# A change to a kernel

A Trainium2 kernel in raw Bass. Each change is traced through the code before it is run; then its result is given, and at the end why.

## The inputs

From the reference program:

~~~python
kernel_name = 'mk_xattn_ffn_d2_seqx_r8_8733a9'
~~~

The reference program's inputs, by name, type and shape:

~~~text
x: float32 [8, 128, 128]
ctx_1024: float32 [8, 128, 128]
L0_xattn_wqg: float32 [128]
L0_xattn_bqg: float32 [128]
L0_xattn_wkg: float32 [128]
L0_xattn_bkg: float32 [128]
L0_xattn_wvg: float32 [128]
L0_xattn_bvg: float32 [128]
L0_xattn_wql: float32 [128]
L0_xattn_bql: float32 [128]
L0_xattn_wkl: float32 [128]
L0_xattn_bkl: float32 [128]
L0_xattn_wvl: float32 [128]
L0_xattn_bvl: float32 [128]
L0_xattn_wp: float32 [128]
L0_xattn_bp: float32 [128]
L0_ffn_sim_matrix: float32 [128, 16]
L0_ffn_gates: float32 [16]
L0_ffn_q_proj: float32 [16, 128, 64]
L0_ffn_k_proj: float32 [16, 128, 64]
L0_ffn_v_proj: float32 [16, 128, 64]
L0_ffn_o_proj: float32 [16, 64, 128]
L1_xattn_Wk: float32 [128, 128]
L1_xattn_bk: float32 [128]
L1_xattn_Wq: float32 [128, 128]
L1_xattn_bq: float32 [128]
L1_xattn_Wc: float32 [128, 128]
L1_xattn_bc: float32 [128]
L1_ffn_Wg: float32 [128, 8]
L1_ffn_W1: float32 [8, 128, 176]
L1_ffn_W2: float32 [8, 128, 176]
L1_ffn_W3: float32 [8, 176, 128]
L1_ffn_Ws1: float32 [128, 352]
L1_ffn_Ws2: float32 [128, 352]
L1_ffn_Ws3: float32 [352, 128]
~~~

## The kernel

This version passes the check below. Parts that the changes do not touch are left out, as marked.

~~~python
import math
from contextlib import ExitStack
import concourse.bass as bass
from concourse import mybir
F32 = mybir.dt.float32
F32R = mybir.dt.float32r
BF16 = mybir.dt.bfloat16
I32 = mybir.dt.int32
ALU = mybir.AluOpType
ACT = mybir.ActivationFunctionType
AX = mybir.AxisListType
NB = 8
T = 128
C = 128
H0, D0 = 4, 32
E0, HD = 16, 64
H1, D1 = 16, 8
E1, HID = 8, 176
HS = 2 * HID
HALF = NB // 2
EPS = 1e-5
NEG = -1e30
RUP = HS + E1 * HID
NSHARED = HS // 128
NROUTED = E1 * HID // 128
NCH = NSHARED + NROUTED + 1
S0_SCALE = C ** -0.5
A_SCALE = HD ** -0.5
S1_SCALE = D1 ** -0.5
Q3 = 4 * NB + 3
NU = 2 * NB
F4 = Q3 + 23
LAST = F4 + 2 * NCH + 4
ON_POOL = 2 * NCH - 2
WQG, BQG, WQL, BQL, WVG, BVG, WVL, BVL, WP = range(9)
R_BP, R_BC, R_BK, R_BQ = range(4)
def bc(ap, axis, n):
    a = ap.unsqueeze(axis)
    shape = list(a.shape)
    shape[axis] = n
    return a.to_broadcast(shape)
def build(nc, x_d, ctx_d, ctxT_d, cols_d, rows_d, kv_d, wattn_d, wqkv_d, wo_d, wa_d, wb_d, wdn_d, wg_d, out_d):
    starts, ends = {}, {}
    with ExitStack() as ctx:
        def sb(name, shape, dt=F32):
            t = ctx.enter_context(nc.sbuf_tensor(name, shape, dt))
            ends[name] = nc.sbuf_base
            starts[name] = nc.sbuf_base - math.prod(shape[1:]) * mybir.dt.size(dt)
            return t
        def over(name, shape, dt, under, skip=0):
            at = starts[under] + skip
            assert at + math.prod(shape[1:]) * mybir.dt.size(dt) <= ends[under]
            return nc.alloc_sbuf_tensor_at(name, shape, dt, offset=at)
        def sem(name):
            return ctx.enter_context(nc.semaphore(name))
# ... lines 56 to 79 left out
        part8 = sb("part8", [128, E1])
        part4 = sb("part4", [128, 4])
        sel4 = sb("sel4", [128, 4, 128], F32R)
        sel = sb("sel", [128, E0, 128], BF16)
        sel2 = sb("sel2", [128, E0 // 2, 2, HD], BF16)
        selw = sb("selw", [128, E1, HID], BF16)
        st = sb("st", [128, 4, NB, 6])
        mv = sb("mv", [128, 4, NB, 2])
        ve = sb("ve", [128, 4, NB])
        rstd = sb("rstd", [128, 4, NB])
        hn = sb("hn", [128, NB])
        rhn = sb("rhn", [128, NB])
        xna = sb("xna", [T, NB, C])
        xnb = sb("xnb", [T, NB, C])
        xn2T = sb("xn2T", [C, NB, T])
        xn4T = xn2T[:, :, :].rearrange("p b t -> p (b t)")
        kw = sb("kw", [C, 2, 2, HALF, D0])
        kb = sb("kb", [C, 2, D0])
        cm = sb("cm", [C, 2, 2 * HALF])
        cs = sb("cs", [C, 2, 2 * HALF])
        sim2 = sb("sim2", [C, E0])
        simn = sb("simn", [C, E0])
        sgate = sb("sgate", [128, E0])
        lg = sb("lg", [T, NB, E0])
        ga = sb("ga", [T, NB, E0])
        f1 = sb("f1", [T, NB, E0])
        f2 = sb("f2", [T, NB, E0])
        gv = sb("gv", [T, 6, NB])
        gin = sb("gin", [T, NB, E0])
        gex = sb("gex", [T, NB, E0])
        rw = sb("rw", [T, NB, E0])
        parts = sb("parts", [T, NB, 128], BF16)
        rwT = sb("rwT", [128, NB, T], BF16)
        wparts = sb("wparts", [T, NB, 128], BF16)
        wT = sb("wT", [128, NB * T], BF16)
        hm = sb("hm", [C, 2, E0, T])
        qk = sb("qk", [T, 2, 2 * HD])
        v2 = sb("v2", [T, 2, 2, HD])
        qkT = sb("qkT", [HD, 2, 2, T])
        s2 = sb("s2", [T, 2, T])
        mx2 = sb("mx2", [T, NB])
        nmx2 = sb("nmx2", [T, NB])
        den2 = sb("den2", [T, NB])
        rden2 = sb("rden2", [T, NB])
        pn = sb("pn", [T, 2, T])
        pT2 = sb("pT2", [T, 2, T])
        aT = sb("aT", [2 * HD, 2, T])
        m16 = sb("m16", [128, E0])
        mixT = sb("mixT", [2 * HD, E0 // 2, T])
        qf = sb("qf", [T, C])
        qsp = sb("qsp", [T, 16, 4, D1])
        ks = sb("ks", [128, NB, 4, T], F32R)
        qs = sb("qs", [128, NB, 4, T], F32R)
        xn3T = sb("xn3T", [C, T])
        vm = sb("vm", [T, 2, H1, 32])
        ksp = sb("ksp", [T, NB * H1, 4, D1])
        exT = sb("exT", [T, 2, 4, 4 * T])
        negm = sb("negm", [T, 2, 4, 4])
        msp = sb("msp", [T, 4, 32])
        mT = sb("mT", [128, 2, T], F32R)
        ysb = sb("ysb", [128, 4, T])
        ry = sb("ry", [T, H1])
        yq = sb("yq", [T, H1, D1])
        yT = sb("yT", [C, 2, T])
        vT = exT[:, 0, :, :].rearrange("p a n -> p (a n)").rearrange("p (v n) -> p v n", v=2)
        bd = exT[:, 1, :, :].rearrange("p a n -> p (a n)").rearrange("p (f v i n) -> p f v i n", f=2, v=2, i=HALF)
        early = hm[:, 1, :, :].rearrange("p e t -> p (e t)")
        sc = early[:, 0:512].rearrange("p (f v i e) -> p f v i e", f=2, v=2, i=HALF)
        sc2 = early[:, 512:1024].rearrange("p (f v i e) -> p f v i e", f=2, v=2, i=HALF)
        ff = hm[:, :, :, :].rearrange("p a e t -> p (a e t)").rearrange("p (k n) -> p k n", n=4 * T)
        gated, hid = ff[:, 0:2, :], ff[:, 2:4, :]
        outT = xna[:, :, :].rearrange("p b c -> p (b c)").rearrange("p (h n) -> p h n", h=2)
        x4hi = over("x4hi", [C, NB * T], F32R, "wqkv")
        x4lo = over("x4lo", [C, NB * T], F32R, "wqkv", 4 * NB * T)
        walo = over("walo", [C, RUP], F32R, "wa")
        wblo = over("wblo", [C, RUP], F32R, "wb")
        wdlo = over("wdlo", [128, NCH, C], F32R, "wdn")
        wparts_up = ks[:, :, :, :].rearrange("p b g t -> p (b g t)")
        wahi, wbhi = wparts_up[:, 0:RUP], wparts_up[:, RUP:2 * RUP]
        wdhi = over("wdhi", [128, NCH, C], F32R, "ksp")
        hparts = qs[:, :, :, :].rearrange("p b g t -> p (b g t)").rearrange("p (k n) -> p k n", n=4 * T)
        hhi, hlo = hparts[:, 0:3, :], hparts[:, 3:6, :]
        psum = ctx.enter_context(nc.psum_tensor("psum", [128, 8, 512], F32))
        PB = [psum[:, i, :] for i in (0, 4, 1, 5, 2, 6, 7, 3)]
        score_pair, turned_pair = psum[:, 0:2, :], psum[:, 2:4, :]
        ld_x = [sem(f"ld_x{i}") for i in range(2)]
        ld_ctx = [sem(f"ld_ctx{i}") for i in range(2)]
        ld_vec = sem("ld_vec")
        ld_ctxT = sem("ld_ctxT")
        ld_attn = sem("ld_attn")
        ld_qkv = sem("ld_qkv")
        ld_o = sem("ld_o")
        ld_up = sem("ld_up")
        ld_dn = sem("ld_dn")
        c_id = sem("c_id"); c_ones = sem("c_ones"); c_pool = sem("c_pool"); pool_step = sem("pool_step")
        c_part = sem("c_part"); c_sel = sem("c_sel")
        zeroed = sem("zeroed")
        dve_step = sem("dve_step")
        ve_ready = sem("ve_ready"); rstd_ready = sem("rstd_ready")
        hn_ready = sem("hn_ready"); rhn_ready = sem("rhn_ready")
        k1_used = sem("k1_used"); s_used = sem("s_used"); x1_ready = sem("x1_ready"); lg_used = sem("lg_used")
        x2_ready = sem("x2_ready"); klo_ready = sem("klo_ready"); khi_ready = sem("khi_ready"); x3_ready = sem("x3_ready"); xbc_ready = sem("xbc_ready")
        nmx_ready = sem("nmx_ready"); mixw_ready = sem("mixw_ready")
        k1_ready = sem("k1_ready"); sim2_ready = sem("sim2_ready"); simsum_ready = sem("simsum_ready")
        ssq_ready = sem("ssq_ready"); simr_ready = sem("simr_ready"); simn_ready = sem("simn_ready")
        egate_ready = sem("egate_ready"); vT_ready = sem("vT_ready")
        xn1_ready = sem("xn1_ready"); s_ready = sem("s_ready"); sc_ready = sem("sc_ready"); sce_ready = sem("sce_ready")
        bd_ready = sem("bd_ready"); att_ready = sem("att_ready")
        xn2_ready = sem("xn2_ready"); xn2T_ps = sem("xn2T_ps"); xn2T_ready = sem("xn2T_ready")
        lg_ps = sem("lg_ps"); gin_ready = sem("gin_ready"); gex_ready = sem("gex_ready")
        parts_ready = sem("parts_ready"); rwT_ps = sem("rwT_ps"); rwT_ready = sem("rwT_ready")
        rb_ready = sem("rb_ready"); hm_ready = sem("hm_ready"); qkv_done = sem("qkv_done")
        qk_ready = sem("qk_ready"); qkT_ps = sem("qkT_ps"); qkT_ready = sem("qkT_ready")
        s2_ps = sem("s2_ps"); s2_ready = sem("s2_ready"); p2_ready = sem("p2_ready"); pn_ready = sem("pn_ready")
        pT2_ps = sem("pT2_ps"); pT2_ready = sem("pT2_ready"); aT_ps = sem("aT_ps"); aT_ready = sem("aT_ready")
        mix_ready = sem("mix_ready"); o_ready = sem("o_ready")
        kp_ready = sem("kp_ready"); ksp_ready = sem("ksp_ready"); ksT_ps = sem("ksT_ps"); ks_ready = sem("ks_ready")
        xn3_ready = sem("xn3_ready"); xn3T_ps = sem("xn3T_ps"); xn3T_ready = sem("xn3T_ready")
        qp_ready = sem("qp_ready"); qsp_ready = sem("qsp_ready"); qsT_ps = sem("qsT_ps"); qs_ready = sem("qs_ready")
        vm_ready = sem("vm_ready")
        s3_ready = sem("s3_ready"); mx3_ready = sem("mx3_ready"); msp_ready = sem("msp_ready")
        mT_ps = sem("mT_ps"); mT_ready = sem("mT_ready"); sT_ready = sem("sT_ready"); ex_ready = sem("ex_ready")
        pv_done = sem("pv_done"); y_ready = sem("y_ready"); z_ps = sem("z_ps"); z_used = sem("z_used"); yT_ps = sem("yT_ps")
        yT_ready = sem("yT_ready"); c_ready = sem("c_ready")
        xn4_ready = sem("xn4_ready"); xn4T_ps = sem("xn4T_ps"); xn4T_ready = sem("xn4T_ready")
        rt_ps = sem("rt_ps"); rt_used = sem("rt_used"); rin_ready = sem("rin_ready"); rex_ready = sem("rex_ready")
        wparts_ready = sem("wparts_ready"); wT_ps = sem("wT_ps"); wT_ready = sem("wT_ready")
        up_ready = sem("up_ready"); gated_ready = sem("gated_ready"); prod_ready = sem("prod_ready")
        hid_ready = sem("hid_ready"); hhi_ready = sem("hhi_ready"); hlo_ready = sem("hlo_ready")
        x4hi_ready = sem("x4hi_ready"); x4lo_ready = sem("x4lo_ready")
        whi_ready = sem("whi_ready"); wlo_ready = sem("wlo_ready"); wdlo_ready = sem("wdlo_ready"); down_done = sem("down_done")
        out_ready = sem("out_ready"); stored = sem("stored")
        def bs(hf):
            return slice(HALF * hf, HALF * hf + HALF)
        def head_rows(h):
            return slice(D0 * h, D0 * h + D0)
        def chunk_rows(ch):
            return min(128, RUP - 128 * ch)
        def is_routed(k):
            return NSHARED <= k % NCH < NSHARED + NROUTED
        def n_routed(k):
            return NROUTED * (k // NCH) + min(max(k % NCH + 1 - NSHARED, 0), NROUTED)
        def routed_chunk(r):
            return (r - 1) // NROUTED * NCH + NSHARED + (r - 1) % NROUTED
        def tail(hf):
            return Q3 + 2 * (HALF * hf + HALF - 1) + 10
        def quarter(j):
            return slice(32 * j, 32 * j + 32)
        def score_bank(j):
            return 2 * (j % 2)
        def turned_score_bank(j):
            return 4 + 3 * (j % 2)
        def key_bank(hf):
            return 0 if hf else 5
        def turned_key_bank(b):
            return (6, 7, 7, 3, 7, 3, 7, 3)[b]
        def keys_of(hf):
            return slice(HALF * H1 * hf, HALF * H1 * hf + HALF * H1)
        def query_bank(b):
            return 7 if b < HALF else 6
        def router_bank(hf):
            return 5 if hf else 6
        def weights_in(hf):
            return tail(hf) + 9
        def b_read(eng, k):
            if is_routed(k):
                eng.wait_ge(prod_ready, n_routed(k))
            else:
                eng.wait_ge(hid_ready, k + 1)
# ... lines 249 to 273 left out
            def link(ins):
                steps[0] += 1
                ins.then_inc(pool_step, 1)
                pool.wait_ge(pool_step, steps[0])
# ... lines 278 to 282 left out
            def power(dst, src, signal):
                nc.gpsimd.tensor_tensor(dst, src, m16[:, 0:src.shape[1]], ALU.pow).then_inc(signal, 1)
            def rstd_of(n, k, b0, b1):
                pool.wait_ge(ve_ready, n)
                power(rstd[:, k, b0:b1], ve[:, k, b0:b1], rstd_ready)
# ... lines 288 to 305 left out
            def fill_vm(b):
                if b >= 2:
                    pool.wait_ge(pv_done, b - 1)
                nc.gpsimd.tensor_copy(vm[:, b % 2, :, 0:D1], cx[:, b, :].rearrange("p (h i) -> p h i", i=D1)).then_inc(vm_ready, 1)
            def add_bc(b):
                pool.wait_ge(xn3_ready, b + 1)
                nc.gpsimd.tensor_tensor(xr[:, b, :], xr[:, b, :], rows[:, R_BC, :], ALU.add).then_inc(xbc_ready, 1)
# ... lines 313 to 319 left out
            def low_part(dst, src, hi):
                return nc.gpsimd.tensor_tensor(dst, src, hi.bitcast(F32), ALU.subtract)
            def split_x4(hf):
                cols4 = slice(512 * hf, 512 * hf + 512)
                pool.wait_ge(x4hi_ready, hf + 1)
                low_part(x4lo[:, cols4], xn4T[:, cols4], x4hi[:, cols4]).then_inc(x4lo_ready, 1)
            def split_up(ch):
                c = slice(128 * ch, 128 * ch + chunk_rows(ch))
                pool.wait_ge(whi_ready, ch + 1)
                low_part(walo[:, c], wa[:, c], wahi[:, c])
                low_part(wblo[:, c], wb[:, c], wbhi[:, c]).then_inc(wlo_ready, 1)
            def split_hidden(k):
                n = chunk_rows(k % NCH)
                pool.wait_ge(hhi_ready, k + 1)
                if k >= 3:
                    pool.wait_ge(down_done, k - 2)
                low_part(hlo[0:n, k % 3, :], hid[0:n, k % 2, :], hhi[0:n, k % 3, :]).then_inc(hlo_ready, 1)
            for s in range(Q3, LAST):
                for b in range(NB):
                    if s == Q3 + 2 * b + 8:
                        rstd_of(5 + NB + b, 3, b, b + 1)
                    if b >= 2 and s == Q3 + 2 * b + 2:
                        fill_vm(b)
                for hf in range(2):
                    if s == tail(hf):
                        split_x4(hf)
                if 0 <= s - F4 + 3 < NCH:
                    split_up(s - F4 + 3)
                if 0 <= s - F4 - 1 < ON_POOL:
                    split_hidden(s - F4 - 1)
        @block.scalar
        def _(act):
            act.dma_start(colsim[:, :], cols_d).then_inc(ld_vec, 16)
            for h in range(H0):
                act.dma_start(kv[head_rows(h), :, :].rearrange("p v e -> p (v e)"), kv_d[h, :].partition_broadcast(D0)).then_inc(ld_vec, 16)
            act.wait_ge(ld_vec, 16 * 6)
            nc.scalar.activation(sgate[:, :], gates[:, :], ACT.Exp, scale=-1.0).then_inc(egate_ready, 1)
            def scaled_values(v, w, b):
                act.wait_ge(ld_ctxT, 16)
                nc.scalar.activation(vT[:, v, :], cxT[:, :], ACT.Identity, bias=cols[:, b:b + 1],
                                     scale=cols[:, w:w + 1]).then_inc(vT_ready, 1)
            def exp_channels(hf):
                act.wait_ge(sc_ready, hf + 1)
                nc.scalar.activation(sc2[:, hf, :, :, :], sc[:, hf, :, :, :], ACT.Exp, scale=S0_SCALE).then_inc(sce_ready, 1)
            def take_xn2T(hf):
                act.wait_ge(xn2T_ps, hf + 1)
                nc.scalar.activation(xn2T[:, bs(hf), :].rearrange("p b t -> p (b t)"), PB[6 + hf][:, :], ACT.Copy).then_inc(xn2T_ready, 1)
            def gate_exp(hf):
                act.wait_ge(gin_ready, hf + 1)
                nc.scalar.activation(gex[:, 0:HALF, :], gin[:, 0:HALF, :], ACT.Exp).then_inc(gex_ready, 1)
            def take_rwT(hf):
                act.wait_ge(rwT_ps, hf + 1)
                nc.scalar.activation(rwT[:, bs(hf), :].rearrange("p b t -> p (b t)"), PB[7 if hf else 2][:, 0:256].bitcast(BF16), ACT.Copy).then_inc(rwT_ready, 1)
            def high_keys(hf):
                act.wait_ge(kp_ready, hf + 1)
                nc.scalar.activation(ksp[:, keys_of(hf), 0:4:2, :].bitcast(F32R), bc(PB[key_bank(hf)][:, :].rearrange("p (h d) -> p h d", d=D1), 2, 2),
                                     ACT.Copy).then_inc(khi_ready, 1)
            def repeat_low_keys(hf):
                act.wait_ge(klo_ready, hf + 1)
                nc.scalar.activation(ksp[:, keys_of(hf), 3, :], ksp[:, keys_of(hf), 1, :], ACT.Copy).then_inc(ksp_ready, 1)
            def take_ks(b):
                act.wait_ge(ksT_ps, b + 1)
                nc.scalar.activation(ks[:, b, :, :].rearrange("p g t -> p (g t)"), PB[turned_key_bank(b)][:, :], ACT.Copy).then_inc(ks_ready, 1)
            scaled_values(0, WVG, BVG)
            exp_channels(0)
            scaled_values(1, WVL, BVL)
            high_keys(0)
            high_keys(1)
            act.wait_ge(c_part, 1)
            nc.scalar.activation(identb[:, :], ident[:, :], ACT.Copy)
            nc.scalar.activation(sel[:, :, :], bc(part16[:, :], 2, 128), ACT.Copy).then_inc(c_sel, 1)
            repeat_low_keys(0)
            take_ks(0)
            take_ks(1)
            take_xn2T(0)
            exp_channels(1)
            repeat_low_keys(1)
            for b in range(2, NB):
                take_ks(b)
            gate_exp(0)
            take_rwT(0)
            def wide_marks():
                nc.scalar.activation(sel2[:, :, :, :].rearrange("p r j d -> p (r j) d"), bc(part16[:, :], 2, HD), ACT.Copy)
                nc.scalar.activation(selw[:, :, :], bc(part8[:, :], 2, HID), ACT.Copy).then_inc(c_sel, 1)
                nc.scalar.activation(sel4[:, :, :], bc(part4[:, :], 2, 128), ACT.Copy).then_inc(c_sel, 1)
            def take_qkv(b):
                act.wait_ge(qkv_done, 4 * b + 4)
                if b >= 2:
                    act.wait_ge(aT_ps, b - 1)
                bank = PB[0 if b % 2 == 0 else 2]
                nc.scalar.activation(qk[:, b % 2, :], bank[:, 0:2 * HD], ACT.Copy)
                nc.scalar.activation(v2[:, b % 2, :, :], bc(bank[:, 2 * HD:3 * HD], 1, 2), ACT.Copy).then_inc(qk_ready, 1)
            def take_qkT(b):
                act.wait_ge(qkT_ps, b + 1)
                if b >= 2:
                    act.wait_ge(s2_ps, b - 1)
                nc.scalar.activation(qkT[:, b % 2, :, :].rearrange("p a t -> p (a t)"), PB[1][0:HD, 0:2 * T], ACT.Copy).then_inc(qkT_ready, 1)
            def exp2(b):
                act.wait_ge(s2_ready, b + 1)
                act.wait_ge(nmx_ready, b + 1)
                if b >= 2:
                    act.wait_ge(pT2_ps, b - 1)
                nc.scalar.activation(pn[:, b % 2, :], s2[:, b % 2, :], ACT.Exp, bias=nmx2[:, b:b + 1], scale=A_SCALE,
                                     accum_out=den2[:, b:b + 1]).then_inc(p2_ready, 1)
            def take_pT(b):
                act.wait_ge(pT2_ps, b + 1)
                if b >= 2:
                    act.wait_ge(aT_ps, b - 1)
                nc.scalar.activation(pT2[:, b % 2, :], PB[3][:, 0:T], ACT.Copy).then_inc(pT2_ready, 1)
            def take_aT(b):
                act.wait_ge(aT_ps, b + 1)
                if b >= 2:
                    act.wait_ge(mix_ready, 2 * (b - 1))
                nc.scalar.activation(aT[:, b % 2, :], PB[3][:, 0:T], ACT.Copy).then_inc(aT_ready, 1)
            def take_xn3T(b):
                act.wait_ge(xn3T_ps, b + 1)
                if b >= 1:
                    act.wait_ge(qp_ready, b)
                nc.scalar.activation(xn3T[:, :], PB[query_bank(b)][:, 0:T], ACT.Copy).then_inc(xn3T_ready, 1)
            def take_qs(b):
                act.wait_ge(qsT_ps, b + 1)
                nc.scalar.activation(qs[:, b, :, :].rearrange("p g t -> p (g t)"), PB[query_bank(b)][:, :], ACT.Copy).then_inc(qs_ready, 1)
            def exp3(h):
                b, p = h // 2, h % 2
                act.wait_ge(sT_ready, h + 1)
                if b >= 2:
                    act.wait_ge(pv_done, b - 1)
                nc.scalar.activation(exT[:, b % 2, 2 * p:2 * p + 2, :], turned_pair, ACT.Exp).then_inc(ex_ready, 1)
            def take_mT(b):
                act.wait_ge(mT_ps, b + 1)
                if b >= 2:
                    act.wait_ge(sT_ready, 2 * (b - 1))
                nc.scalar.activation(mT[:, b % 2, :], PB[1][:, 0:T], ACT.Copy).then_inc(mT_ready, 1)
            def take_y(b):
                act.wait_ge(pv_done, b + 1)
                if b >= 1:
                    act.wait_ge(z_ps, b)
                nc.scalar.activation(ysb[:, :, :].rearrange("p g t -> p (g t)"), PB[3][:, :], ACT.Copy).then_inc(y_ready, 1)
            def take_yT(b):
                act.wait_ge(yT_ps, b + 1)
                if b >= 2:
                    act.wait_ge(c_ready, b - 1)
                nc.scalar.activation(yT[:, b % 2, :], PB[5][:, 0:T], ACT.Copy).then_inc(yT_ready, 1)
            def take_xn4T(hf):
                act.wait_ge(xn4T_ps, hf + 1)
                nc.scalar.activation(xn4T[:, 512 * hf:512 * hf + 512], PB[router_bank(hf)][:, :], ACT.Copy).then_inc(xn4T_ready, 1)
                act.wait_ge(xn4T_ready, hf + 1)
                nc.scalar.activation(x4hi[:, 512 * hf:512 * hf + 512], xn4T[:, 512 * hf:512 * hf + 512], ACT.Copy).then_inc(x4hi_ready, 1)
            def high_weights(ch):
                n = chunk_rows(ch)
                c = slice(128 * ch, 128 * ch + n)
                if ch == 0:
                    act.wait_ge(ld_up, 48)
                    act.wait_ge(ld_dn, 32)
                    act.wait_ge(ksT_ps, NB)
                    act.wait_ge(sT_ready, NU)
                nc.scalar.activation(wahi[:, c], wa[:, c], ACT.Copy)
                nc.scalar.activation(wbhi[:, c], wb[:, c], ACT.Copy)
                nc.scalar.activation(wdhi[0:n, ch, :], wdn[0:n, ch, :], ACT.Copy).then_inc(whi_ready, 1)
            def high_hidden(k):
                n = chunk_rows(k % NCH)
                act.wait_ge(hid_ready, k + 1)
                if k >= 3:
                    act.wait_ge(down_done, k - 2)
                nc.scalar.activation(hhi[0:n, k % 3, :], hid[0:n, k % 2, :], ACT.Copy).then_inc(hhi_ready, 1)
            def router_exp(hf):
                act.wait_ge(rin_ready, hf + 1)
                nc.scalar.activation(gex[:, 0:HALF, 0:E1], gin[:, 0:HALF, 0:E1], ACT.Exp).then_inc(rex_ready, 1)
            def take_wT(hf):
                act.wait_ge(wT_ps, hf + 1)
                nc.scalar.activation(wT[:, 512 * hf:512 * hf + 512], PB[router_bank(hf)][:, 0:256].bitcast(BF16), ACT.Copy).then_inc(wT_ready, 1)
            def silu(k):
                act.wait_ge(up_ready, k + 1)
                if k >= 2:
                    b_read(act, k - 2)
                n = chunk_rows(k % NCH)
                nc.scalar.activation(gated[0:n, k % 2, :], PB[0 if k % 2 == 0 else 2][0:n, :], ACT.Silu).then_inc(gated_ready, 1)
            def result(hf):
                act.wait_ge(down_done, NCH * (hf + 1))
                nc.scalar.activation(outT[:, hf, :], PB[5 if hf else 6][:, :], ACT.Copy).then_inc(out_ready, 1)
            for s in range(LAST):
                if s - F4 in (NCH + 3, 2 * NCH + 3):
                    result(0 if s - F4 == NCH + 3 else 1)
                if s == 1:
                    wide_marks()
                if s == 4:
                    take_xn2T(1)
                if s == 13:
                    take_rwT(1)
                for b in reversed(range(NB)):
                    if s == 4 * b + 4:
                        take_qkv(b)
                    if s == 4 * b + 5:
                        take_qkT(b)
                    if s == 4 * b + 7:
                        exp2(b)
                    if s == 4 * b + 9:
                        take_pT(b)
                    if s == 4 * b + 10:
                        take_aT(b)
                    if s == 4 * b + 16:
                        take_xn3T(b)
                    if s == 4 * b + 19:
                        take_qs(b)
                if s == 10:
                    gate_exp(1)
                if 0 <= s - Q3 - 3 < NU:
                    exp3(s - Q3 - 3)
                for b in range(NB):
                    if s == Q3 + 2 * b + 5:
                        take_y(b)
                    if s == Q3 + 2 * b + 7:
                        take_yT(b)
                    if s == Q3 + 2 * b + 2:
                        take_mT(b)
                for hf in range(2):
                    if s == tail(hf):
                        take_xn4T(hf)
                    if s == tail(hf) + 5:
                        router_exp(hf)
                    if s == weights_in(hf):
                        take_wT(hf)
                if 0 <= s - F4 + 3 < NCH:
                    high_weights(s - F4 + 3)
                if 0 <= s - F4 < 2 * NCH:
                    silu(s - F4)
                if 0 <= s - F4 - 1 < 2 * NCH:
                    high_hidden(s - F4 - 1)
        @block.vector
        def _(dve):
            steps = [0]
            def link(ins):
                steps[0] += 1
                ins.then_inc(dve_step, 1)
                dve.wait_ge(dve_step, steps[0])
            V = nc.vector
            def stats(k, b0, b1):
                for b in range(b0, b1):
                    ins = V.bn_stats(st[:, k, b, :], xr[:, b, :])
                link(ins)
                for b in range(b0, b1):
                    ins = V.bn_aggr(mv[:, k, b, :], st[:, k, b, :])
                link(ins)
                V.tensor_scalar(ve[:, k, b0:b1], mv[:, k, b0:b1, 1], EPS, None, ALU.add).then_inc(ve_ready, 1)
            def normalise(dst, k, b0, b1, n, signal):
                dve.wait_ge(rstd_ready, n)
                for b in range(b0, b1):
                    ins = V.tensor_scalar(dst[:, b, :], xr[:, b, :], mv[:, k, b, 0:1], rstd[:, k, b:b + 1],
                                          ALU.subtract, ALU.mult)
                ins.then_inc(signal, 1)
            def greatest(l, vi, e, n):
                link(V.tensor_reduce(gv[:, vi, 0:n], l, AX.X, ALU.max))
                link(V.tensor_tensor(ga[:, 0:n, 0:e], l, bc(gv[:, vi, 0:n], 2, e), ALU.is_equal))
            def earliest(f, vi, e, n):
                link(V.tensor_tensor(ga[:, 0:n, 0:e], ga[:, 0:n, 0:e], bc(order[:, E0 - e:E0], 1, n), ALU.mult))
                link(V.tensor_reduce(gv[:, vi, 0:n], ga[:, 0:n, 0:e], AX.X, ALU.max))
                link(V.tensor_tensor(f, ga[:, 0:n, 0:e], bc(gv[:, vi, 0:n], 2, e), ALU.is_equal))
# ... lines 577 to 616 left out
            def sim_norm():
                dve.wait_ge(simsum_ready, 1)
                V.tensor_scalar(sim2[:, :], PB[7][:, 0:E0], 1e-24, None, ALU.max).then_inc(ssq_ready, 1)
            def gate_levels():
                dve.wait_ge(egate_ready, 1)
                link(V.tensor_scalar(sgate[:, :], sgate[:, :], 1.0, None, ALU.add))
                V.reciprocal(sgate[:, :], sgate[:, :])
# ... lines 624 to 657 left out
            def low_keys(hf):
                dve.wait_ge(khi_ready, hf + 1)
                V.tensor_tensor(ksp[:, keys_of(hf), 1, :], PB[key_bank(hf)][:, :].rearrange("p (h d) -> p h d", d=D1),
                                ksp[:, keys_of(hf), 0, :], ALU.subtract).then_inc(klo_ready, 1)
            def channel_softmax(hf):
                w = sc[:, hf, :, :, :].rearrange("p v i e -> p (v i) e")
                e = sc2[:, hf, :, :, :].rearrange("p v i e -> p (v i) e")
                dve.wait_ge(zeroed, 1)
                dve.wait_ge(sce_ready, hf + 1)
                link(V.tensor_reduce(cs[:, hf, :], e, AX.X, ALU.add))
                link(V.reciprocal(cs[:, hf, :], cs[:, hf, :]))
                link(V.scalar_tensor_tensor(out=w, in0=e, scalar=wp2[:, 0:1], in1=bc(cs[:, hf, :], 2, D0), op0=ALU.mult, op1=ALU.mult))
            def turn_heads(hf):
                w = sc[:, hf, :, :, :].rearrange("p v i e -> p (v i) e")
                for h in range(H0):
                    r = head_rows(h)
                    ins = V.transpose(bd[r, hf, :, :, r].rearrange("p v i e -> p (v i) e"), w[r, :, :])
                ins.then_inc(bd_ready, 1)
            def after_channels(hf):
                dve.wait_ge(att_ready, hf + 1)
                x = xr[:, bs(hf), :].rearrange("p b c -> p (b c)")
                V.tensor_tensor(x, x, PB[4 + hf][:, :], ALU.add).then_inc(x1_ready, 1)
                dve.wait_ge(x1_ready, hf + 1)
                stats(1, HALF * hf, HALF * hf + HALF)
            def norms(hf):
                n = hn[:, bs(hf)]
                link(V.tensor_tensor(n, rstd[:, 1, bs(hf)], rstd[:, 1, bs(hf)], ALU.mult))
                link(V.scalar_tensor_tensor(out=n, in0=n, scalar=float(C), in1=mv[:, 1, bs(hf), 1], op0=ALU.mult, op1=ALU.mult))
                V.tensor_scalar(n, n, 1e-24, None, ALU.max).then_inc(hn_ready, 1)
            def gate(hf, step):
                l, g0, mark = lg[:, 0:HALF, :], gv[:, 0, 0:HALF], f1[:, 0:HALF, :]
                if step == 0:
                    dve.wait_ge(lg_ps, hf + 1)
                    dve.wait_ge(rhn_ready, hf + 1)
                    V.tensor_tensor(l, PB[5 if hf else 1][:, 0:HALF * E0].rearrange("p (b e) -> p b e", e=E0),
                                    bc(rhn[:, bs(hf)], 2, E0), ALU.mult).then_inc(lg_used, 1)
                    dve.wait_ge(lg_used, hf + 1)
                    link(V.tensor_tensor(l, l, bc(sgate[:, :], 1, HALF), ALU.subtract))
                two_best(E0, HALF, step)
                if step == 4:
                    link(V.tensor_scalar(gv[:, 1, 0:HALF], g0, 0.0, None, ALU.is_le))
                    link(V.tensor_tensor(mark, mark, bc(gv[:, 1, 0:HALF], 2, E0), ALU.mult))
                    link(V.scalar_tensor_tensor(out=f2[:, 0:HALF, :], in0=l, scalar=0.0, in1=mark, op0=ALU.is_gt, op1=ALU.max))
                    link(V.tensor_scalar(g0, g0, 0.0, None, ALU.max))
                    V.scalar_tensor_tensor(out=gin[:, 0:HALF, :], in0=l, scalar=0.0, in1=bc(g0, 2, E0),
                                           op0=ALU.max, op1=ALU.subtract).then_inc(gin_ready, 1)
                if step == 5:
                    dve.wait_ge(gex_ready, hf + 1)
                    weigh(E0, HALF, f2[:, 0:HALF, :])
                if step == 6:
                    dve.wait_ge(zeroed, 2)
                    three_parts(E0, HALF, parts, HALF * hf).then_inc(parts_ready, 1)
# ... lines 710 to 738 left out
            for step in range(7):
                gate(0, step)
            def scale_hidden(i):
                b, q = i // 4, i % 4
                dve.wait_ge(rb_ready, i + 1)
                if i >= 8:
                    dve.wait_ge(qkv_done, i - 7)
                V.tensor_tensor(hm[:, b % 2, 4 * q:4 * q + 4, :], bc(xn2T[:, b, :], 1, 4),
                                PB[4 if i % 2 == 0 else 6][:, :].rearrange("p (e t) -> p e t", e=4), ALU.mult).then_inc(hm_ready, 1)
            def split(src, dst, hi, lo):
                s4 = bc(src[:, :].rearrange("p (h d) -> p h d", d=D1), 2, 2)
                link(V.tensor_copy(dst[:, :, hi, :].bitcast(F32R), s4))
                return V.tensor_tensor(dst[:, :, lo, :], s4, dst[:, :, hi, :], ALU.subtract)
# ... lines 752 to 764 left out
            def softmax2_norm(b):
                dve.wait_ge(p2_ready, b + 1)
                link(V.reciprocal(rden2[:, b:b + 1], den2[:, b:b + 1]))
                V.tensor_scalar(pn[:, b % 2, :], pn[:, b % 2, :], rden2[:, b:b + 1], None, ALU.mult).then_inc(pn_ready, 1)
            def mix(b, i):
                dve.wait_ge(mixw_ready, 2 * b + i + 1)
                dve.wait_ge(aT_ready, b + 1)
                if b >= 1:
                    dve.wait_ge(o_ready, b)
                V.tensor_tensor(mixT[:, 4 * i:4 * i + 4, :], bc(aT[:, b % 2, :], 1, 4),
                                PB[5][:, :].rearrange("p (r t) -> p r t", r=4), ALU.mult).then_inc(mix_ready, 1)
            def after_mixture(b):
# ... lines 777 to 780 left out
            def softmax3(h):
                b, p = h // 2, h % 2
                dve.wait_ge(s3_ready, h + 1)
                if b >= 2:
                    dve.wait_ge(msp_ready, b - 1)
                V.tensor_reduce(negm[:, b % 2, 2 * p:2 * p + 2, :], score_pair.rearrange("p j (g k) -> p j g k", g=4),
                                AX.X, ALU.max, negate=True).then_inc(mx3_ready, 1)
# ... lines 788 to 802 left out
            def after_attention(b):
                dve.wait_ge(c_ready, b + 1)
                dve.wait_ge(xbc_ready, b + 1)
                V.tensor_tensor(xr[:, b, :], xr[:, b, :], PB[5][:, 0:C], ALU.add).then_inc(x3_ready, 1)
                dve.wait_ge(x3_ready, b + 1)
                stats(3, b, b + 1)
            def route(hf, step):
                if step == 0:
                    dve.wait_ge(rt_ps, hf + 1)
                    V.tensor_copy(lg[:, 0:HALF, 0:E1], PB[router_bank(hf)][:, 0:HALF * E1].rearrange("p (b e) -> p b e", e=E1)).then_inc(rt_used, 1)
                    dve.wait_ge(rt_used, hf + 1)
                two_best(E1, HALF, step)
                if step == 3:
                    V.tensor_tensor(gin[:, 0:HALF, 0:E1], lg[:, 0:HALF, 0:E1], bc(gv[:, 0, 0:HALF], 2, E1), ALU.subtract).then_inc(rin_ready, 1)
            def route_weights(hf, step):
                if step == 0:
                    dve.wait_ge(rex_ready, hf + 1)
                    weigh(E1, HALF, f1[:, 0:HALF, 0:E1])
                if step == 1:
                    dve.wait_ge(zeroed, 3)
                    three_parts(E1, HALF, wparts, HALF * hf).then_inc(wparts_ready, 1)
            def hidden(k):
                ch = k % NCH
                n = chunk_rows(ch)
                bank = PB[7 if k % 2 == 0 else 1][0:n, :]
                dve.wait_ge(gated_ready, k + 1)
                if k >= 2:
                    dve.wait_ge(hlo_ready, k - 1)
                if not is_routed(k):
                    V.tensor_tensor(hid[0:n, k % 2, :], gated[0:n, k % 2, :], bank, ALU.mult).then_inc(hid_ready, 1)
                    return
                V.tensor_tensor(hid[:, k % 2, :], gated[:, k % 2, :], bank, ALU.mult).then_inc(prod_ready, 1)
                dve.wait_ge(prod_ready, n_routed(k))
                V.tensor_tensor(hid[:, k % 2, :], hid[:, k % 2, :], PB[3 if n_routed(k) % 2 == 1 else 4][:, :], ALU.mult).then_inc(hid_ready, 1)
            def low_down(ch):
                n = chunk_rows(ch)
                dve.wait_ge(whi_ready, ch + 1)
                V.tensor_tensor(wdlo[0:n, ch, :], wdn[0:n, ch, :], wdhi[0:n, ch, :].bitcast(F32), ALU.subtract).then_inc(wdlo_ready, 1)
            def low_hidden(k):
                n = chunk_rows(k % NCH)
                dve.wait_ge(hhi_ready, k + 1)
                dve.wait_ge(down_done, k - 2)
                dve.wait_ge(hlo_ready, k)
                V.tensor_tensor(hlo[0:n, k % 3, :], hid[0:n, k % 2, :], hhi[0:n, k % 3, :].bitcast(F32), ALU.subtract).then_inc(hlo_ready, 1)
            scale_hidden(0)
            scale_hidden(1)
            dve.wait_ge(c_pool, 3)
            for s in range(LAST):
                for b in reversed(range(NB)):
                    if s == 4 * b + 7:
                        softmax2_max(b)
                    if s == 4 * b + 8:
                        softmax2_norm(b)
                    if s == 4 * b + 11:
                        mix(b, 0)
                    if s == 4 * b + 12:
                        mix(b, 1)
                    if s == 4 * b + 14:
                        after_mixture(b)
                    if s == 4 * b + 15:
                        normalise(xna, 2, b, b + 1, 5 + b, xn3_ready)
                    if s == 4 * b + 18:
                        split_q(b)
                if s + 2 < 4 * NB:
                    scale_hidden(s + 2)
                if s == 0:
                    channel_softmax(1)
                if s == 1:
                    turn_heads(1)
                if s == 2:
                    after_channels(1)
                if s == 3:
                    normalise(xnb, 1, HALF, NB, 4, xn2_ready)
                    norms(1)
                if 6 <= s < 13:
                    gate(1, s - 6)
                if 0 <= s - Q3 < NU:
                    softmax3(s - Q3)
                for b in range(NB):
                    if s == Q3 + 2 * b + 1:
                        split_m(b)
                    if s == Q3 + 2 * b + 6:
                        divide(b)
                    if s == Q3 + 2 * b + 8:
                        after_attention(b)
                    if s == Q3 + 2 * b + 9:
                        normalise(xnb, 3, b, b + 1, 5 + NB + b, xn4_ready)
                for hf in range(2):
                    if 0 <= s - tail(hf) - 1 < 4:
                        route(hf, s - tail(hf) - 1)
                    if 0 <= s - tail(hf) - 6 < 2:
                        route_weights(hf, s - tail(hf) - 6)
                if 0 <= s - F4 < 2 * NCH:
                    hidden(s - F4)
                if 0 <= s - F4 + 2 < NCH:
                    low_down(s - F4 + 2)
                if ON_POOL <= s - F4 - 1 < 2 * NCH:
                    low_hidden(s - F4 - 1)
        @block.tensor
        def _(pe):
            mm = nc.tensor.matmul
            tr = nc.tensor.transpose
            pe.wait_ge(c_ones, 1)
            def sum_keys(hf):
                pe.wait_ge(ld_ctx[hf], 16)
                for i in range(HALF):
                    b = HALF * hf + i
                    for h in range(H0):
                        r = head_rows(h)
                        last = mm(PB[1 + 2 * hf][r, D0 * i:D0 * i + D0], ones[:, 0:D0], cx[:, b, r], start=True, stop=True)
                last.then_inc(k1_ready, 1)
            def sum_queries(hf):
                pe.wait_ge(xn1_ready, hf + 1)
                for i in range(HALF):
                    b = HALF * hf + i
                    for h in range(H0):
                        r = head_rows(h)
                        mm(PB[2 * hf][r, D0 * i:D0 * i + D0], xna[:, b, r], cx[:, b, r], start=True, stop=True)
                        last = mm(PB[2 * hf][r, HALF * D0 + i:HALF * D0 + i + 1], xna[:, b, r], ones[:, 0:1], start=True, stop=True)
                last.then_inc(s_ready, 1)
            def add_rows(bank, r):
                pe.wait_ge(ld_vec, 16 * 6)
                pe.wait_ge(c_id, 1)
                mm(bank[:, :], ident[:, :], bc(rows[:, r, :], 1, HALF), start=True, stop=False)
            def project_keys(hf):
                if hf == 1:
                    pe.wait_ge(s_used, 1)
                add_rows(PB[key_bank(hf)], R_BK)
                pe.wait_ge(ld_attn, 16)
                pe.wait_ge(ld_ctxT, 16)
                for i in range(HALF):
                    b = HALF * hf + i
                    last = mm(PB[key_bank(hf)][:, C * i:C * i + C], cxT[:, T * b:T * b + T], wattn[:, 0, :], start=False, stop=(i == HALF - 1))
                last.then_inc(kp_ready, 1)
            def turn_keys(b):
                if b == 1:
                    pe.wait_ge(ssq_ready, 1)
                if b == 2:
                    pe.wait_ge(ks_ready, 2)
                if b == 3:
                    pe.wait_ge(k1_used, 2)
                if b >= 4:
# ... lines 945 to 950 left out
            def attend_channels(hf):
                pe.wait_ge(bd_ready, hf + 1)
                for i in range(HALF):
                    b = HALF * hf + i
                    for v in range(2):
                        last = mm(PB[4 + hf][:, C * i:C * i + C], vT[:, v, T * b:T * b + T], bd[:, hf, v, i, :],
                                  start=False, stop=(v == 1 and i == HALF - 1))
                last.then_inc(att_ready, 1)
            def turn_x2(hf):
                pe.wait_ge(ks_ready, 7 if hf else 1)
                pe.wait_ge(xn2_ready, hf + 1)
                for i in range(HALF):
                    last = tr(PB[6 + hf][:, T * i:T * i + T], xnb[:, HALF * hf + i, :], ident[:, :])
                last.then_inc(xn2T_ps, 1)
            def gate_logits(hf):
                if hf:
                    pe.wait_ge(x1_ready, 2)
                else:
                    pe.wait_ge(k1_used, 1)
                pe.wait_ge(xn2T_ready, hf + 1)
                for i in range(HALF):
                    last = mm(PB[5 if hf else 1][:, E0 * i:E0 * i + E0], xn2T[:, HALF * hf + i, :], simn[:, :], start=True, stop=True)
                last.then_inc(lg_ps, 1)
            def turn_rw(hf):
                if hf:
                    pe.wait_ge(xn2T_ready, 2)
                else:
                    pe.wait_ge(s_used, 2)
                pe.wait_ge(parts_ready, hf + 1)
                for i in range(HALF):
                    last = tr(PB[7 if hf else 2][:, 0:256].bitcast(BF16)[:, T * i:T * i + T], parts[:, HALF * hf + i, :], identb[:, :])
                last.then_inc(rwT_ps, 1)
# ... lines 983 to 1004 left out
            def spread(i):
                b, q = i // 4, i % 4
                pe.wait_ge(rwT_ready, b // HALF + 1)
                if i == 0:
                    pe.wait_ge(x1_ready, 1)
                if i == 1:
                    pe.wait_ge(xn2T_ready, 1)
                if i >= 2:
                    pe.wait_ge(hm_ready, i - 1)
                for e in range(4):
                    last = mm(PB[4 if i % 2 == 0 else 6][:, T * e:T * e + T], sel[:, 4 * q + e, :], rwT[:, b, :],
                              start=True, stop=True)
                last.then_inc(rb_ready, 1)
            def project(i):
# ... lines 1019 to 1026 left out
                for e in range(4 * q, 4 * q + 4):
                    last = mm(bank[:, 0:3 * HD], hm[:, b % 2, e, :], wqkv[:, e, :], start=(e == 0), stop=(e == E0 - 1))
                last.then_inc(qkv_done, 1)
            def turn_qk(b):
# ... lines 1031 to 1037 left out
            def scores2(b):
                pe.wait_ge(qkT_ready, b + 1)
                mm(PB[1][:, 0:T], qkT[:, b % 2, 0, :], qkT[:, b % 2, 1, :], start=True, stop=True).then_inc(s2_ps, 1)
# ... lines 1041 to 1047 left out
            def attend2(b):
                pe.wait_ge(pT2_ready, b + 1)
                mm(PB[3][:, 0:T], v2[:, b % 2, :, :].rearrange("p j d -> p (j d)"), pT2[:, b % 2, :], start=True, stop=True).then_inc(aT_ps, 1)
# ... lines 1051 to 1063 left out
            def project_o(b):
# ... lines 1065 to 1067 left out
                for r in range(E0 // 2):
                    last = mm(PB[5][:, 0:C], mixT[:, r, :], wo[:, r, :], start=(r == 0), stop=(r == E0 // 2 - 1))
                last.then_inc(o_ready, 1)
            def turn_x3(b):
# ... lines 1072 to 1079 left out
            def project_q(b):
                pe.wait_ge(xn3T_ready, b + 1)
                mm(PB[query_bank(b)][:, 0:C], xn3T[:, :], wattn[:, 1, :], start=True, stop=True).then_inc(qp_ready, 1)
# ... lines 1083 to 1145 left out
            def project_c(b):
                pe.wait_ge(yT_ready, b + 1)
                mm(PB[5][:, 0:C], yT[:, b % 2, :], wattn[:, 2, :], start=True, stop=True).then_inc(c_ready, 1)
# ... lines 1149 to 1157 left out
            def router(hf):
                pe.wait_ge(xn4T_ready, hf + 1)
                if hf == 0:
                    pe.wait_ge(ld_up, 48)
                for i in range(HALF):
                    b = HALF * hf + i
                    last = mm(PB[router_bank(hf)][:, E1 * i:E1 * i + E1], xn4T[:, T * b:T * b + T], wg[:, :], start=True, stop=True)
                last.then_inc(rt_ps, 1)
            def turn_w(hf):
                pe.wait_ge(rt_used, hf + 1)
                pe.wait_ge(wparts_ready, hf + 1)
                for i in range(HALF):
                    last = tr(PB[router_bank(hf)][:, 0:256].bitcast(BF16)[:, T * i:T * i + T], wparts[:, HALF * hf + i, :], identb[:, :])
                last.then_inc(wT_ps, 1)
            def up(k):
                hf, ch = k // NCH, k % NCH
                n = chunk_rows(ch)
                c0 = 128 * ch
                cols4 = slice(512 * hf, 512 * hf + 512)
                def three(bank, hi, lo):
                    for j, (w, x) in enumerate(((hi, x4hi), (hi, x4lo), (lo, x4hi))):
                        last = mm(bank[0:n, :], w[:, c0:c0 + n], x[:, cols4], start=(j == 0), stop=(j == 2))
                    return last
                if k < 2:
                    pe.wait_ge(mx3_ready, NU)
                    pe.wait_ge(ex_ready, NU)
                    if k == 1:
                        pe.wait_ge(mT_ready, NB)
                else:
                    pe.wait_ge(gated_ready, k - 1)
                    b_read(pe, k - 2)
                pe.wait_ge(x4lo_ready, hf + 1)
                if hf == 0:
                    pe.wait_ge(wlo_ready, ch + 1)
                three(PB[0 if k % 2 == 0 else 2], wahi, walo)
                last = three(PB[7 if k % 2 == 0 else 1], wbhi, wblo)
                if is_routed(k):
                    r = n_routed(k)
                    if r == 1:
                        pe.wait_ge(z_used, NB)
                    if r >= 3:
                        pe.wait_ge(hid_ready, routed_chunk(r - 2) + 1)
                    pe.wait_ge(wT_ready, hf + 1)
                    last = mm(PB[3 if r % 2 == 1 else 4][:, :], selw[:, :, :].rearrange("p e j -> p (e j)")[:, c0 - 128 * NSHARED:c0 - 128 * NSHARED + 128],
                              wT[:, 512 * hf:512 * hf + 512], start=True, stop=True)
                last.then_inc(up_ready, 1)
            def down(k):
                hf, ch = k // NCH, k % NCH
                n = chunk_rows(ch)
                bank = PB[5 if hf else 6]
                pe.wait_ge(hhi_ready, k + 1)
                if ch == 0:
                    pe.wait_ge(wT_ready, hf + 1)
                if hf == 0:
                    pe.wait_ge(wdlo_ready, ch + 1)
                for j, (w, h) in enumerate(((wdhi, hhi), (wdlo, hhi), (wdhi, hlo))):
                    if j == 2:
                        pe.wait_ge(hlo_ready, k + 1)
                    last = mm(bank[:, :], w[0:n, ch, :], h[0:n, k % 3, :], start=(ch == 0 and j == 0), stop=(ch == NCH - 1 and j == 2))
                last.then_inc(down_done, 1)
                if ch == 0:
                    pe.wait_ge(x3_ready, HALF * (hf + 1))
                    for i in range(HALF):
                        mm(bank[:, T * i:T * i + T], xr[:, HALF * hf + i, :], ident[:, :], start=False, stop=False)
            spread(0)
            spread(1)
            for s in range(LAST):
                if s == 2:
                    attend_channels(1)
                if s == 4:
                    turn_x2(1)
                if s == 5:
                    gate_logits(1)
                if s == 13:
                    turn_rw(1)
                for b in reversed(range(NB)):
                    if s == 4 * b + 5:
                        turn_qk(b)
                    if s == 4 * b + 6:
                        scores2(b)
                    if s == 4 * b + 9:
                        turn_p(b)
                    if s == 4 * b + 10:
                        attend2(b)
                    if s == 4 * b + 11:
                        spread_pairs(b, 0)
                    if s == 4 * b + 12:
                        spread_pairs(b, 1)
                    if s == 4 * b + 13:
                        project_o(b)
                    if s == 4 * b + 16:
                        turn_x3(b)
                    if s == 4 * b + 17:
                        project_q(b)
                    if s == 4 * b + 19:
                        turn_q(b)
                if s + 2 < 4 * NB:
                    spread(s + 2)
                if s < 4 * NB:
                    project(s)
                if 0 <= s - Q3 < NU:
                    scores3(s - Q3)
                if 0 <= s - Q3 - 3 < NU:
                    turned_scores(s - Q3 - 3)
                for b in range(NB):
                    if s == Q3 + 2 * b + 5:
                        attend3(b)
                    if s == Q3 + 2 * b + 6:
                        turn_y(b)
                    if s == Q3 + 2 * b + 7:
                        turn_divided(b)
                    if s == Q3 + 2 * b + 8:
                        project_c(b)
                    if s == Q3 + 2 * b + 2:
                        turn_m(b)
                for hf in range(2):
                    if s == tail(hf):
                        turn_x4(hf)
                    if s == tail(hf) + 1:
                        router(hf)
                    if s == weights_in(hf):
                        turn_w(hf)
                if 0 <= s - F4 < 2 * NCH:
                    up(s - F4)
                if 0 <= s - F4 - 3 < 2 * NCH:
                    down(s - F4 - 3)
def kernel(**inputs):
    import numpy as np
    import concourse.bacc as bacc
    from concourse.bass_utils import run_bass_kernel_spmd
    a = {k: np.asarray(v) for k, v in inputs.items()}
    xa, fa, xb, fb = "L0_xattn_", "L0_ffn_", "L1_xattn_", "L1_ffn_"
    ctx = a["ctx_1024"]
    kvecs = np.stack([a[xa + n] for n in ("wkg", "bkg", "wkl", "bkl")])
    first = 128 * NSHARED
    laid = {
        "x": a["x"].transpose(1, 0, 2),
        "ctx": ctx.transpose(1, 0, 2),
        "ctxT": ctx.reshape(NB * T, C).T,
        "cols": np.stack([a[xa + n] for n in ("wqg", "bqg", "wql", "bql", "wvg", "bvg", "wvl", "bvl", "wp")] + list(a[fa + "sim_matrix"].T), axis=1),
# ... lines 1298 to 1309 left out
    for name, v in laid.items():
        v = np.ascontiguousarray(v)
        arrays[f"{name}_dram"] = v
        args.append(nc.dram_tensor(f"{name}_dram", v.shape, mybir.dt.from_np(v.dtype), kind="ExternalInput").ap())
    out = nc.dram_tensor("out_dram", (C, NB * T), F32, kind="ExternalOutput").ap()
# ... lines 1315 to 1318 left out
~~~

## The check

Each version is built for the chip and then run in the instruction-level simulator with its race detector on. The run must end, and the outputs must be finite and agree with the reference within bounds. A version can fail by a data race, a semaphore race, a deadlock, NaN or inf, wrong values, a read of memory that it has not written, or a refusal by the build. The simulator fills memory that was never written with NaN and refuses most reads of bytes that still belong to an earlier tile.

## Change 1, to the kernel above

~~~diff
--- before.py
+++ after.py
@@ -143,7 +143,7 @@
         yT = sb("yT", [C, 2, T])
         vT = exT[:, 0, :, :].rearrange("p a n -> p (a n)").rearrange("p (v n) -> p v n", v=2)
         bd = exT[:, 1, :, :].rearrange("p a n -> p (a n)").rearrange("p (f v i n) -> p f v i n", f=2, v=2, i=HALF)
-        early = hm[:, 1, :, :].rearrange("p e t -> p (e t)")
+        early = mixT[:, :, :].rearrange("p r t -> p (r t)")
         sc = early[:, 0:512].rearrange("p (f v i e) -> p f v i e", f=2, v=2, i=HALF)
         sc2 = early[:, 512:1024].rearrange("p (f v i e) -> p f v i e", f=2, v=2, i=HALF)
         ff = hm[:, :, :, :].rearrange("p a e t -> p (a e t)").rearrange("p (k n) -> p k n", n=4 * T)
@@ -394,9 +394,11 @@
             take_xn2T(0)
             exp_channels(1)
             repeat_low_keys(1)
-            for b in range(2, NB):
+            for b in range(2, 5):
                 take_ks(b)
             gate_exp(0)
+            for b in range(5, NB):
+                take_ks(b)
             take_rwT(0)
             def wide_marks():
                 nc.scalar.activation(sel2[:, :, :, :].rearrange("p r j d -> p (r j) d"), bc(part16[:, :], 2, HD), ACT.Copy)
@@ -502,9 +504,9 @@
                     result(0 if s - F4 == NCH + 3 else 1)
                 if s == 1:
                     wide_marks()
-                if s == 4:
+                if s == 5:
                     take_xn2T(1)
-                if s == 13:
+                if s == 12:
                     take_rwT(1)
                 for b in reversed(range(NB)):
                     if s == 4 * b + 4:
@@ -869,13 +871,15 @@
                     channel_softmax(1)
                 if s == 1:
                     turn_heads(1)
-                if s == 2:
+                if s == 3:
                     after_channels(1)
-                if s == 3:
+                if s == 4:
                     normalise(xnb, 1, HALF, NB, 4, xn2_ready)
                     norms(1)
-                if 6 <= s < 13:
-                    gate(1, s - 6)
+                if s == 6:
+                    gate(1, 0)
+                if 6 <= s < 12:
+                    gate(1, s - 5)
                 if 0 <= s - Q3 < NU:
                     softmax3(s - Q3)
                 for b in range(NB):
@@ -1222,13 +1226,13 @@
             spread(0)
             spread(1)
             for s in range(LAST):
-                if s == 2:
+                if s == 3:
                     attend_channels(1)
-                if s == 4:
+                if s == 5:
                     turn_x2(1)
-                if s == 5:
+                if s == 6:
                     gate_logits(1)
-                if s == 13:
+                if s == 12:
                     turn_rw(1)
                 for b in reversed(range(NB)):
                     if s == 4 * b + 5:
~~~

### Trace

1. The diff, hunk by hunk.
 - `early`: the view behind `sc` and `sc2` moves from `hm[:, 1]` to `mixT`.
 - ACT prelude: `gate_exp(0)` moves from after `take_ks(7)` to between `take_ks(4)` and `take_ks(5)` (`gin`, `gex`, `ks`, banks PB[7], PB[3]).
 - ACT loop: `take_xn2T(1)` 4→5, `take_rwT(1)` 13→12 (PB[7]).
 - DVE loop: `after_channels(1)` 2→3, `normalise`/`norms(1)` 3→4; `gate(1, 0)` and `gate(1, 1)` at 6, then steps 2 to 6 at 7 to 11.
 - PE loop: `attend_channels(1)` 2→3 (PB[5]), `turn_x2(1)` 4→5 (PB[7]), `gate_logits(1)` 5→6 (PB[5]), `turn_rw(1)` 13→12 (PB[7]).

2. Size of the new view. `mixT` is `[128, 8, 128]` F32, so the flattened free length is 1024. `sc` takes 0:512 and `sc2` 512:1024, each 2·2·4·32 = 512. Both fit exactly and the dtype is unchanged. The old view had 2048 columns; the printed uses stop at 1024. No allocation grows.

3. Does a write to `mixT` hit live `sc` or `sc2`? The printed writers of `mixT` are `mix(b, i)`, first at s = 11 (`mix(0, 0)`, columns 0:512) and s = 12 (columns 512:1024). The last reads of the old contents are `channel_softmax(1)` at s = 0 (reads `sc2` after `sce_ready` 2, writes `sc`) and `turn_heads(1)` at s = 1. ACT's read of `sc` and write of `sc2` end before `sce_ready` 2, on which DVE waits. `turn_heads(1)` signals `bd_ready` 2, PE waits for it at s = 3, and `mix(0, 0)` waits for `mixw_ready` 1 from PE at s = 11. The overwrite is ordered after every read.

4. Does anything read `mixT` early? The printed reader is `project_o`, first at s = 13, with its waits left out; it needs both `mix` calls of b = 0. `hm[:, 1]` now belongs only to `scale_hidden(4)` onward, first at s = 2. That removes an alias, so the one-trip delay of the channel work cannot meet `hm`. `vT` and `bd` live in `exT`, whose next writer is `exp3(0)` at Q3 + 3 = 38, long after `attend_channels(1)` at 3.

5. Channel path at its new trips. PE s = 3: `attend_channels(1)` waits `bd_ready` 2 (DVE s = 1). DVE reaches s = 1 through `scale_hidden(3)`, needing `rb_ready` 4 from `spread(3)` at PE s = 1. PE s = 2 needs `spread(4)` with `hm_ready` 3 and `project(2)`; both come from work DVE does up to s = 1. DVE s = 3 first runs `scale_hidden(5)`, which needs `spread(5)` at PE s = 3, itself needing `hm_ready` 4. Then `att_ready` 2 is met, and `x1_ready` 2 is posted. PB[5] has no other printed user between s = 2 and s = 3.

6. Normalise and turn. DVE s = 4 `normalise` waits `rstd_ready` 4, fed by Pool from the fourth `ve_ready`, which `stats(1, ...)` posts at s = 3. PE s = 5 `turn_x2(1)` waits `xn2_ready` 2 and `ks_ready` 7; `ks_ready` 7 means `take_ks(6)` has read PB[7], the last key turn there. ACT s = 5 `take_xn2T(1)` waits `xn2T_ps` 2. PE s = 4 demands `hm_ready` 5 at most, which DVE reaches at s = 2. ACT s = 4 `take_qkv(0)` needs `qkv_done` 4 from PE s = 3. No wait points back to ACT s = 5. Then `take_qkT(0)` waits on `turn_qk(0)`, later in the same PE trip. Acyclic.

7. Gate of half 1. PE s = 6 `gate_logits(1)` waits `x1_ready` 2 (DVE 3) and `xn2T_ready` 2 (ACT 5). DVE s = 6 first needs `rb_ready` 9, from `spread(8)` in PE s = 6 with `hm_ready` 7 (DVE 4); `lg_ps` 2 is posted earlier in that PE trip. The calls give `gate(1, 0)`, then s - 5 = 1 at s = 6, 2 at 7, 4 at 9, 5 at 10, 6 at 11: seven steps in order, none repeated.

8. Does step 5 at DVE s = 10 cycle with ACT `gate_exp(1)` at s = 10? `gate_exp(1)` needs `gin_ready` 2 (DVE 9) and sits after `take_aT(0)`, which needs `attend2(0)` at PE s = 10. PE gets there after `scores2(1)` (`qkT_ready` 2, ACT 9) and needs `pT2_ready` 1 (ACT 9). `pT2_ps` 1 comes from `turn_p(0)` at PE 9, fed by `softmax2_norm(0)` at DVE 8. PE s = 9 needs `hm_ready` 10, DVE 7. Nothing waits on DVE s = 10, so `gex_ready` 2 arrives. `gex` of half 0 was consumed by `gate(0, 5)`, before DVE posts `gin_ready` 2.

9. Turning the weights at 12. `parts_ready` 2 comes from DVE s = 11. Before it DVE runs `mix(0, 0)` (`mixw_ready` 1 from PE 11, `aT_ready` 1 from ACT 10) and `scale_hidden(13)` (PE 11). PE s = 12 starts with `turn_rw(1)`, needing no ACT s = 12 work; ACT s = 12 starts with `take_rwT(1)`. PB[7] was emptied by `xn2T_ready` 2, on which `turn_rw(1)` waits. Its next user is the query work at s = 16. `spread(16)` at PE s = 14 wants `rwT_ready` 2 from ACT 12. This is earlier than before and ordered.

10. Can `gate_exp(0)` before `take_ks(5)` deadlock? It waits `gin_ready` 1, which needs `gate(0, 0..4)`, hence `lg_ps` 1 from `gate_logits(0)`. That call waits `k1_used` 1 and `xn2T_ready` 1; ACT posts the latter in `take_xn2T(0)`, before `take_ks(2)`. A cycle needs PE to place `gate_logits(0)` behind a `turn_keys` that waits on `ks_ready` 6 or more. Bank reuse suggests that only for b = 7 (PB[3] after b = 5). The tail of `turn_keys` and PE's prelude order are left out, so this cannot be closed fully. The printed ACT order takes `xn2T` after key 1, which suits logits early on PE. The residual risk stays here.

11. Same move, data side: `gate_exp(0)` touches `gin` and `gex`, `take_ks` touches `ks` and key banks; they are disjoint. `ks_ready` still counts batches in order, so 7 keeps its meaning. `take_rwT(0)` still follows `take_ks(7)`.

12. Weighing. The riskiest new access is `mix(0, 0)` writing over `sc`; `dve.wait_ge(mixw_ready, 2 * b + i + 1)` behind `pe.wait_ge(bd_ready, hf + 1)` closes it. The trip shifts give no cycle and no unordered bank use in printed lines. The one open possibility is a prelude deadlock around `gate_exp(0)`, unsupported by any printed line. The forecast is a pass.

Verdict before the run: it passes the check (chance of passing: 79 in 100).

### Result

The version passed the check.

## Why change 1 passed

A near version failed with a data race:

~~~text
RaceCondition: Single-core race (core 0)
WRITE(hm) without proper synchronization with prior op READ(hm) which is DVE instruction #132, but this WRITE is only synchronized with DVE instructions through #130.
Prior Instruction I-1082 : DVE StreamTranspose out=[dt.float32@exT_set+3072:[[4096, 32], [128, 8], [1, 32]]] in=[dt.float32@hm_set+2304:[[4096, 32], [1, 256]]] 
Current Instruction I-1087 : DVE TensorTensor wait:S[rb_ready]>=5 out=[dt.float32@hm_set+2048:[[4096, 128], [1, 512]]] in=[dt.float32@xn2T_set+128:[[1024, 128], [0, 4], [1, 128]], dt.float32@psum_set+1024:[[4096, 128], [1, 512]]] op=AluOpType.mult  update:S[hm_ready]++1
~~~

From that version to this one:

~~~diff
--- before.py
+++ after.py
@@ -144,5 +144,5 @@
         vT = exT[:, 0, :, :].rearrange("p a n -> p (a n)").rearrange("p (v n) -> p v n", v=2)
         bd = exT[:, 1, :, :].rearrange("p a n -> p (a n)").rearrange("p (f v i n) -> p f v i n", f=2, v=2, i=HALF)
-        early = hm[:, 1, :, :].rearrange("p e t -> p (e t)")
+        early = mixT[:, :, :].rearrange("p r t -> p (r t)")
         sc = early[:, 0:512].rearrange("p (f v i e) -> p f v i e", f=2, v=2, i=HALF)
         sc2 = early[:, 512:1024].rearrange("p (f v i e) -> p f v i e", f=2, v=2, i=HALF)
~~~

The riskiest place is the life of `sc`, last read by `V.transpose` in `turn_heads(1)` at s = 1. In the near version `early` was `hm[:, 1]`, and `scale_hidden(4)` writes `hm[:, 1, 0:4]` at s = 2. The message names that pair: the transpose reads `hm_set+2304` for 256 elements, and the `TensorTensor` waiting on `rb_ready` >= 5 writes 512 from `hm_set+2048`.

The kernel before the change used the same overlay. There `attend_channels(1)` at PE s = 2 came before `spread(4)`, so `rb_ready` 5 lay behind `pe.wait_ge(bd_ready, hf + 1)` and the transposes were covered. Moving `attend_channels(1)` to s = 3 puts `spread(4)` ahead of that wait. Its own `hm_ready` 3 comes from `scale_hidden(2)` at s = 0, before the transposes.

With `early` on `mixT`, the first overwrite is `mix(0, 0)` at s = 11. It waits for `aT_ready` 1, which follows `attend2(0)` at PE s = 10, well after PE took `bd_ready` 2 at s = 3.

The deciding rule comes from the message: a DVE write over bytes that an earlier DVE instruction read needs synchronization; queue order does not suffice. The Trainium skill's VectorE page reports measured stale data from a missing wait only for read-after-write, so whether this write-after-read would do harm on the chip is not shown.

The trace in hindsight. Steps 3 and 4 decided it: the last reads of `sc` end at s = 1, `bd_ready` 2 is taken at PE s = 3, and `mixT` is first written at s = 11. Step 4 saw that the delay "cannot meet `hm`", but did not say that the old `attend_channels(1)` at s = 2 had protected the alias. Step 3 leaned on `mixw_ready`, whose increment is in the left-out `spread_pairs`; the printed `aT_ready` chain closes the same point. Step 10 guessed at the hidden tail of `turn_keys`; the pass settles that `gate_exp(0)` ahead of `take_ks(5)` does not deadlock in the simulator. The left-out waits of `project` and `turn_p` behind steps 5 and 8 likewise held there.

To carry over. When a PE stage is moved past another in an unrolled schedule, check which later semaphore posts had carried its wait to other engines, and whether a buffer overlaid on shared storage relied on that order for its reuse.
